# A change to a kernel

A Trainium2 kernel in raw Bass. Each change is traced through the code before it is run; then its result is given, and at the end why.

## The inputs

From the reference program:

~~~python
kernel_name = 'mk_adj_resnorm_d2_adj_r2_d7da6c'
~~~

The reference program's inputs, by name, type and shape:

~~~text
x: float32 [128, 64, 384]
adj: float32 [128, 64, 64]
L0_gnn_wq: float32 [384, 384]
L0_gnn_bq: float32 [384]
L0_gnn_wk: float32 [384, 384]
L0_gnn_bk: float32 [384]
L0_gnn_wv: float32 [384, 384]
L0_gnn_bv: float32 [384]
L0_gnn_wo: float32 [384, 384]
L0_gnn_bo: float32 [384]
L0_gnn_w1: float32 [384, 1536]
L0_gnn_b1: float32 [1536]
L0_gnn_w2: float32 [1536, 384]
L0_gnn_b2: float32 [384]
L0_gnn_alpha1: float32 [384]
L0_gnn_gamma1: float32 [384]
L0_gnn_alpha2: float32 [384]
L0_gnn_gamma2: float32 [384]
L1_gnn_Wq: float32 [384, 384]
L1_gnn_Wk: float32 [384, 384]
L1_gnn_Wv: float32 [384, 384]
L1_gnn_bv: float32 [384]
L1_gnn_Wo: float32 [384, 384]
L1_gnn_bo: float32 [384]
~~~

## The kernel

This version passes the check below. Parts that the changes do not touch are left out, as marked.

~~~python
from contextlib import ExitStack
import concourse.bass as bass
from concourse import mybir
F32 = mybir.dt.float32
F32R = mybir.dt.float32r
ALU = mybir.AluOpType
ACT = mybir.ActivationFunctionType
AX_X = mybir.AxisListType.X
P = 128
GRAPHS, NODES, D = 128, 64, 384
TOKENS = GRAPHS * NODES
TILES = 2
GROUP = TILES * P
GB = GROUP // NODES
NG = TOKENS // GROUP
KT = D // P
H0, H1 = 8, 12
DH0, DH1 = D // H0, D // H1
F = 1536
FC = F // P
FP = FC // 2
# ... lines 22 to 24 left out
SCALE0, SCALE1 = float(DH0) ** -0.5, float(D) ** -0.5
N_TURNED = TILES * P // 32
def head_blocks(heads):
    dh = D // heads
    blocks, span = [], []
    for t in range(KT):
        own = [h for h in range(heads) if h * dh < (t + 1) * P and (h + 1) * dh > t * P]
# ... lines 32 to 40 stand in the diff
def layer0(nc, block, sem, x, xT, adj, w, next_w, x2, x2T, next_x, scratch, shared):
# ... lines 42 to 53 stand in the diff
        attn_W = shared["W"]
        for n in ("wq", "wk", "wv", "wo"):
# ... lines 56 to 67 stand in the diff
        work = sb("a_work", [P, sum(n for _, n in sizes)])
        start = {name: sum(n for _, n in sizes[:i]) for i, (name, _) in enumerate(sizes)}
        v = {name: work[:, start[name]:start[name] + n] for name, n in sizes}
        xt_raw, turned_raw = shared["xt_raw"][:], v["ctx"]
        x_bo, x_res, ctxt, x1, x1_b2, z, blocks = (
# ... lines 73 to 79 stand in the diff
        prob = v["p"].rearrange("p (t c) -> p t c", t=TILES)
        pt = v["pt"].rearrange("p (t c) -> p t c", t=TILES)
        silu = v["silu"].rearrange("p (s c) -> p s c", s=2)
        adj_in = sb("a_adj", [P, TILES, NODES])
        xt = shared["xt"]
        ctx_t = [sb(f"a_ctxt_{s}", [P, KT, GROUP], F32R) for s in ("hi", "lo")]
        x1_t = [sb(f"a_x1t_{s}", [P, KT, GROUP], F32R) for s in ("hi", "lo")]
        with ExitStack() as before:
            hid_stage = [before.enter_context(nc.sbuf_tensor(f"a_hid_stage{i}", [P, RING, 512], F32)) for i in range(2)]
        hid = [sb(f"a_hid_{s}", [P, RING, 512], F32R) for s in ("hi", "lo")]
        smax = sb("a_smax", [P, TILES, H0])
        rden = sb("a_rden", [P, TILES, H0])
        ssq1, ssq2, ssq3 = (sb(f"a_ssq{i}", [P, TILES]) for i in (1, 2, 3))
# ... lines 93 to 98 stand in the diff
        p_stored, pt_loaded, ctx_stored, ctxt_loaded, x1_stored, x1t_loaded = (
            sem(n) for n in ("p_stored", "pt_loaded", "ctx_stored", "ctxt_loaded", "x1_stored", "x1t_loaded"))
        v_swapped = [sem(f"v_swapped{t}") for t in range(TILES)]
        pairs_zeroed, ones_set = sem("pairs_zeroed"), sem("ones_set")
        qk_mm, v_mm, s_mm, pv_mm, o_mm, f1_mm, f2_mm = (
            sem(n) for n in ("qk_mm", "v_mm", "s_mm", "pv_mm", "o_mm", "f1_mm", "f2_mm"))
# ... lines 105 to 112 stand in the diff
                             "mean_done", "x2_done", "res_done"))
        p_turned, ctx_turned, x1_turned, z_turned = (
            sem(n) for n in ("p_turned", "ctx_turned", "x1_turned", "z_turned"))
        half_set, xbo_done, v_kept, rstd1_done, x1b2_done, rstd2_done, rstd3_done, xres_done = (
            sem(n) for n in ("half_set", "xbo_done", "v_kept", "rstd1_done", "x1b2_done",
                             "rstd2_done", "rstd3_done", "xres_done"))
        ms1_done, ms2_done, ms3_done = (sem(f"ms{i}_done") for i in (1, 2, 3))
        SLOT = KT * D
        first_at = [start["q"] + i * SLOT for i in range(3)] + [start["z"]]
# ... lines 122 to 128 stand in the diff
        w1_slots.append(hid_stage[0][:])
        w2_slots = [work[:, start["silu"] + i * D:start["silu"] + (i + 1) * D] for i in range(2)]
        w2_slots += [hid_stage[1][:].rearrange("p r c -> p (r c)")[:, i * D:(i + 1) * D] for i in range(4)]
        w_loaded = [sem(f"w_loaded{i}") for i in range(len(pieces))]
        w1_loaded = [sem(f"w1_loaded{i}") for i in range(len(w1_slots))]
        w2_loaded = [sem(f"w2_loaded{i}") for i in range(len(w2_slots))]
        w1_hi, w1_lo, w2_hi, w2_lo = (sem(n) for n in ("w1_hi", "w1_lo", "w2_hi", "w2_lo"))
        next_loaded = [sem(f"next_loaded{i}") for i in range(4)]
        next_hi, next_lo = sem("next_hi"), sem("next_lo")
        def stage(piece):
            _, _, _, _, k, at = piece
            return work[:, at:at + k * D].rearrange("p (k c) -> p k c", k=k)
        def load_piece(sp, piece, loaded, by_block):
            _, dram, _, t, k, _ = piece
            if by_block:
                rows_of = dram.rearrange("(m k i) c -> m i k c", k=KT, i=32)
                for m in range(4):
# ... lines 146 to 156 stand in the diff
        @block.sync
        def _(sp):
            def load_xt(g):
                wait(sp, xt_lo, g)
                sp.dma_start(xt_raw.rearrange("p (k n) -> p k n", k=KT), xT[g]).then_inc(xt_loaded, 16)
            def load_adj(g):
                wait(sp, biased, TILES * g)
                sp.dma_start(adj_in[:], adj[g]).then_inc(adj_loaded, 16)
            def load_x(g):
                wait(sp, y1_done, TILES * g)
# ... lines 167 to 170 left out
            def swap_v(g, t):
                a, b = TILES * t, TILES * t + 1
                sp.wait_ge(v_kept, TILES * g + t + 1)
                sp.dma_start(v_pairs[64:P, a, VE:2 * VE], v_nat[0:64, t, VE:2 * VE]).then_inc(v_swapped[t], 16)
                sp.dma_start(v_pairs[0:64, b, 0:VE], v_nat[64:P, t, 0:VE]).then_inc(v_swapped[t], 16)
            def store_p(g, t):
                sp.wait_ge(p_turned, TILES * g + t + 1)
                for s in range(P // 32):
                    sp.dma_start(scratch["p"][s, t], prob[32 * s:32 * s + 32, t, :].rearrange("p (u c) -> p u c", u=4)).then_inc(
# ... lines 180 to 190 left out
            def load_ctxt(g):
                sp.wait_ge(ctx_stored, 16 * N_TURNED * (g + 1))
                sp.dma_start(turned_raw, scratch["ctxt"]).then_inc(ctxt_loaded, 16)
# ... lines 194 to 196 left out
            def load_x1t(g):
                sp.wait_ge(x1_stored, 16 * N_TURNED * (g + 1))
                sp.dma_start(x1t_raw(g), scratch["x1t"]).then_inc(x1t_loaded, 16)
# ... lines 200 to 206 left out
            def load_row(dst, name, loaded):
                sp.dma_start(dst[:], w[name].rearrange("(a d) -> a d", a=1).broadcast_to([P, D])).then_inc(loaded, 16)
# ... lines 209 to 211 left out
                sp.dma_start(b1[:], w["b1"]).then_inc(const_loaded, 16)
            def load_late():
                for name in ("alpha2", "gamma2"):
# ... lines 215 to 221 stand in the diff
                rows_of = w["w1"].rearrange("(m k i) c -> m i k c", k=KT, i=32)
                for m in range(4):
                    sp.dma_start(w1_slots[i % len(w1_slots)][32 * m:32 * m + 32],
# ... lines 225 to 231 left out
            def load_next():
                sp.wait_ge(o_mm, TILES * NG)
# ... lines 234 to 243 stand in the diff
            load_adj(0)
            load_xt(1)
            load_piece(sp, pieces[WO], w_loaded[WO], by_block=True)
            for i in range(2):
                load_w1(i)
            def load_next_x():
                sp.wait_ge(xt_lo, NG)
                sp.wait_ge(x2t_stored, 16 * N_TURNED)
                sp.dma_start(xt_raw, next_x).then_inc(shared["next_xt_loaded"], 16)
# ... lines 253 to 318 left out
        def _(pe):
            def mm3(out, lhs, rhs, first, last):
                for n, (a, b) in enumerate(((0, 0), (1, 0), (0, 1))):
                    r = pe.matmul(out, lhs[a], rhs[b], start=first and n == 0, stop=last and n == 2)
                return r
            QK = ((("wk", 1), ("wk", 2)), (("wk", 0), ("wq", 0)), (("wq", 1), ("wq", 2)))
            def qk(g):
                pe.wait_ge(xt_lo, g + 1)
                for u in range(3):
                    if isinstance(g, int) and g == 0:
# ... lines 329 to 334 stand in the diff
                        for k in range(KT):
                            r = mm3(A[u][:, s * GROUP:(s + 1) * GROUP],
                                    [W[n][j][:, k, m * P:(m + 1) * P] for j in range(2)],
                                    [xt[j][:, k, :] for j in range(2)], k == 0, k == KT - 1)
                    r.then_inc(qk_mm, 1)
# ... lines 340 to 349 stand in the diff
                    r = mm3(V_BANK[t][:, 0:D], [xt[j][:, k, t * P:(t + 1) * P] for j in range(2)],
                            [W["wv"][j][:, k, :] for j in range(2)], k == 0, k == KT - 1)
                r.then_inc(v_mm, 1)
            def pv(g, t, new):
# ... lines 354 to 367 stand in the diff
                        vv = v_pairs[:, n, :].rearrange("p (r h c) -> p h r c", r=2, h=H0 // 2)[:, h]
# ... lines 369 to 405 stand in the diff
                    pe.wait_ge(x1t_lo, f + 1)
                if p < 3 and new:
# ... lines 408 to 414 stand in the diff
                        r = mm3(A[p % 3][:, s * GROUP:(s + 1) * GROUP],
# ... lines 416 to 425 stand in the diff
                    for t in range(TILES):
                        c = s * GROUP + t * P
                        r = mm3(ACC[t][:, 0:D], [hid[j][:, p % RING, c:c + P] for j in range(2)],
                                [W["w2"][j][:, 2 * p + s, :] for j in range(2)],
                                p == 0 and s == 0, p == FP - 1 and s == 1)
                r.then_inc(f2_mm, 1)
            def step(g, new=True, nxt=True, back=True, ffn=True):
                b, f = g - 1, g - 2
                if back:
# ... lines 435 to 442 stand in the diff
                    for t in range(TILES):
# ... lines 444 to 460 stand in the diff
                    qk(g + 1)
                    for t in range(TILES):
# ... lines 463 to 474 left out
            step(NG + 1, new=False, nxt=False, back=False)
        @block.scalar
# ... lines 477 to 483 stand in the diff
            def w2_high(which):
                for i in which:
                    act.wait_ge(w2_loaded[i % len(w2_slots)], 16 * (i // len(w2_slots) + 1))
                    act.activation(W["w2"][0][:, i, :], w2_slots[i % len(w2_slots)], ACT.Copy).then_inc(w2_hi, 1)
            def split_x(g):
                act.wait_ge(xt_loaded, 16 * (g + 1))
# ... lines 490 to 506 stand in the diff
                act.wait_ge(v_done, TILES * g + t + 1)
                wait(act, pv_mm, TILES * (g - 1) + t + 1)
                act.activation(v_pairs[0:64, a, 0:VE], v_nat[0:64, t, 0:VE], ACT.Copy)
                act.activation(v_pairs[64:P, b, VE:2 * VE], v_nat[64:P, t, VE:2 * VE], ACT.Copy).then_inc(v_kept, 1)
            def exp(g, t):
                act.wait_ge(shifted, TILES * g + t + 1)
                wait(act, pv_mm, TILES * (g - 1) + t + 1)
                src = prob[:, t, :].rearrange("p (h r q j) -> p r h q j", r=2, q=2, j=32)
                dst = pt[:, t, :].rearrange("p (r q h j) -> p r h q j", r=2, q=2, j=32)
# ... lines 516 to 525 left out
            def ctxt_high(g):
                act.wait_ge(ctxt_loaded, 16 * (g + 1))
                wait(act, o_mm, TILES * g)
                act.activation(ctx_t[0][:].rearrange("p k (n j) -> p k n j", j=32),
                               turned_raw.rearrange("p (n k j) -> p k n j", k=KT, j=32), ACT.Copy).then_inc(ctxt_hi, 1)
# ... lines 531 to 535 left out
            def hidden(f, p):
                act.wait_ge(f1_mm, FP * f + p + 1)
# ... lines 538 to 541 left out
                wait(act, hid_lo, FP * f + p - 1)
# ... lines 543 to 546 left out
                r.then_inc(silu_done, 1)
                act.wait_ge(silu_done, FP * f + p + 1)
                wait(act, f2_mm, FP * f + p + 1 - RING)
                act.activation(hid[0][:, p % RING, :], silu[:, p % 2, :], ACT.Copy).then_inc(hid_hi, 1)
            def square(src, done, out, result, n, t, junk, bias=0.0):
                act.wait_ge(done, n)
                act.activation(junk, src[:, t, :], ACT.Square, bias=bias, scale=ROOT, accum_out=out[:, t:t + 1]).then_inc(result, 1)
            def mean_square(f):
                for t in range(TILES):
                    square(z, y2_done, ssq2, sq2_done, TILES * f + t + 1, t, silu[:, t, 0:D])
            def variance(e):
                for t in range(TILES):
                    square(z, mean_done, ssq3, sq3_done, 2 * (e + 1), t, v["q"][:, t * D:(t + 1) * D], bias=nmean_c[:, t:t + 1])
            split_x(0)
# ... lines 561 to 567 stand in the diff
            def next_x():
                act.wait_ge(shared["next_xt_loaded"], 16)
                act.wait_ge(v_mm, TILES * NG)
                act.activation(xt[0][:].rearrange("p k (n j) -> p k n j", j=32),
                               xt_raw.rearrange("p (n k j) -> p k n j", k=KT, j=32), ACT.Copy).then_inc(shared["next_xt_hi"], 1)
# ... lines 573 to 654 left out
            last["scalar"] = (lambda: mean_square(NG - 1), lambda: variance(NG - 1))
        @block.vector
# ... lines 657 to 664 stand in the diff
                    dve.tensor_tensor(W["w2"][1][:, i, :], w2_slots[i % len(w2_slots)], W["w2"][0][:, i, :].bitcast(F32),
                                      ALU.subtract).then_inc(w2_lo, 1)
            def split_x(g):
                dve.wait_ge(xt_hi, g + 1)
                dve.tensor_tensor(xt[1][:].rearrange("p k n -> p (k n)"), xt_raw,
# ... lines 670 to 681 stand in the diff
                dve.tensor_tensor(dst[1][:].rearrange("p k (n j) -> p k n j", j=32),
                                  raw.rearrange("p (n k j) -> p k n j", k=KT, j=32),
                                  dst[0][:].bitcast(F32).rearrange("p k (n j) -> p k n j", j=32),
                                  ALU.subtract).then_inc(done, 1)
            def take_v(g, t):
# ... lines 687 to 689 left out
                dve.tensor_tensor(v_by_head[:, t, :, :, 0:DH0],
                                  V_BANK[t][:, 0:D].rearrange("p (h r d) -> p h r d", r=2, d=DH0),
                                  bv[:].rearrange("p (h r d) -> p h r d", r=2, d=DH0), ALU.add).then_inc(v_done, 1)
            def hidden_low(f, p):
# ... lines 694 to 709 stand in the diff
                dve.tensor_tensor(s, s, smax[:, t, :].unsqueeze(2).broadcast_to([P, H0, NODES]),
                                  ALU.subtract).then_inc(shifted, 1)
            def turn_p(g, t):
                dve.wait_ge(exp_done, TILES * g + t + 1)
                dve.transpose(prob[:, t, :], pt[:, t, :]).then_inc(p_turned, 1)
            def take_ctx(g, t):
                o = PV_BANK[t][:, 0:2 * VE].rearrange("p (h c) -> p h c", c=VW)
                dve.wait_ge(pv_mm, TILES * g + t + 1)
                dve.reciprocal(rden[:, t, :], o[:, :, DH0]).then_inc(rden_done, 1)
                dve.wait_ge(rden_done, TILES * g + t + 1)
                if t == 0:
                    if not isinstance(g, int) or g > 1:
                        dve.wait_ge(x1t_lo, g)
                dve.tensor_tensor(ctxt[:, t, :].rearrange("p (h c) -> p h c", h=H0), o[:, :, 0:DH0],
                                  rden[:, t, :].unsqueeze(2).broadcast_to([P, H0, DH0]), ALU.mult).then_inc(ctx_done, 1)
            def turn_ctx(g, t):
                dve.wait_ge(ctx_done, TILES * g + t + 1)
# ... lines 727 to 754 left out
            def rms_norm(e):
                dve.wait_ge(rstd2_done, e + 1)
                for t in range(TILES):
                    dve.scalar_tensor_tensor(out=z[:, t, :], in0=z[:, t, :], scalar=rstd2[:, t:t + 1],
                                             in1=rows["alpha2"][:], op0=ALU.mult, op1=ALU.mult).then_inc(z_scaled, 1)
                dve.wait_ge(xres_done, e + 1)
                for t in range(TILES):
                    dve.wait_ge(z_scaled, TILES * e + t + 1)
                    dve.scalar_tensor_tensor(out=z[:, t, :], in0=z[:, t, :], scalar=1.0, in1=x_res[:, t, :], op0=ALU.mult,
                                             op1=ALU.add, accum_out=zsum[:, t:t + 1]).then_inc(z_done, 1)
                dve.wait_ge(z_done, TILES * (e + 1))
                dve.tensor_scalar(nmean[:], zsum[:], -1.0 / D, None, ALU.mult).then_inc(mean_done, 1)
                dve.tensor_scalar(nmean_c[:], zsum[:], -ROOT / D, None, ALU.mult).then_inc(mean_done, 1)
            def layer_norm(e, stored):
                dve.wait_ge(rstd3_done, e + 1)
                for t in range(TILES):
                    dve.tensor_scalar(z[:, t, :], z[:, t, :], nmean[:, t:t + 1], rstd3[:, t:t + 1],
                                      ALU.add, ALU.mult).then_inc(x2_done, 1)
# ... lines 773 to 778 left out
                for t in range(TILES):
                    dve.wait_ge(z_turned, TILES * e + t + 1)
                    dve.tensor_tensor(z[:, t, :], z[:, t, :], shared["bo"][:], ALU.add).then_inc(res_done, 1)
            split_x(0)
            for i in range(WV + 1):
# ... lines 784 to 793 stand in the diff
            take_k(0)
            for t in range(TILES):
                take_v(0, t)
            split_x(1)
            def next_x():
                dve.wait_ge(shared["next_xt_hi"], 1)
                dve.tensor_tensor(xt[1][:].rearrange("p k (n j) -> p k n j", j=32),
                                  xt_raw.rearrange("p (n k j) -> p k n j", k=KT, j=32),
                                  xt[0][:].bitcast(F32).rearrange("p k (n j) -> p k n j", j=32),
                                  ALU.subtract).then_inc(shared["next_xt_lo"], 1)
            def step(g, new=True, nxt=True, back=True, ffn=True, late=True):
                b, f, e = g - 1, g - 2, g - 3
                first, second = new and not back, back and not ffn
                ahead = nxt and isinstance(g, int) and g < 3
                if ahead and not first:
                    split_x(g + 1)
                if back:
                    for t in range(TILES):
                        take_ctx(b, t)
                    for t in range(TILES):
# ... lines 814 to 820 stand in the diff
                    for t in range(TILES):
                        turn_p(g, t)
                if ahead:
                    take_k(g + 1)
                if first:
                    low(pieces[WO], w_hi, WO + 1, w_lo)
# ... lines 827 to 893 left out
        def _(pool):
# ... lines 895 to 966 left out
def layer1(nc, block, sem, x2, x2T, adj, out, shared, last, free):
    VW = DH1 + 1
    VE = H1 // 2 * VW
    S = H1 * NODES
    ROWS = P // DH1
    QK_SCALE = (0.5 * SCALE1) ** 0.5
    with ExitStack() as ctx:
        def sb(name, shape, dt=F32):
            return ctx.enter_context(nc.sbuf_tensor(name, shape, dt))
# ... lines 976 to 979 left out
        V_BANK, PV_BANK, TURN_BANK = (3, 1), (2, 0), (3, 2)
        W = {n: shared["W"][n.lower()] for n in ("Wq", "Wk", "Wv", "Wo")}
        ident = shared["ident"]
# ... lines 983 to 985 left out
        adj_in = sb("b_adj", [P, TILES, NODES])
        v_pairs = sb("b_v_pairs", [P, GB, 2 * VE])
        v_nat = sb("b_v_nat", [P, TILES, 2 * VE])
        v_by_head = v_nat[:].rearrange("p t (r h c) -> p t h r c", r=2, c=VW)
        qk_t = sb("b_qk", [P, 2 * KT, GROUP])
        score, prob, pt = (sb(f"b_{n}", [P, TILES, S]) for n in ("score", "p", "pt"))
# ... lines 992 to 998 left out
        xt_loaded, xt_hi, xt_lo = (shared[n] for n in ("next_xt_loaded", "next_xt_hi", "next_xt_lo"))
        res_loaded, adj_loaded, out_stored = (sem("b_" + n) for n in ("res_loaded", "adj_loaded", "out_stored"))
        v_swapped = [sem(f"b_v_swapped{t}") for t in range(TILES)]
        qk_mm, v_mm, s_mm, pt_mm, pv_mm, ct_mm, o_mm = (sem("b_" + n) for n in (
            "qk_mm", "v_mm", "s_mm", "pt_mm", "pv_mm", "ct_mm", "o_mm"))
        q_done, exp_done, pt_done, ctxt_hi = (sem("b_" + n) for n in ("q_done", "exp_done", "pt_done", "ctxt_hi"))
        k_done, v_done, biased, maxed, magnitude, rden_done, rden_masked, ctx_done, ctxt_lo = (
# ... lines 1006 to 1008 left out
        v_kept, shifted, var_done, rstd_done, shift_done = (
            sem("b_" + n) for n in ("v_kept", "shifted", "var_done", "rstd_done", "shift_done"))
        @block.sync
        def _(sp):
# ... lines 1013 to 1060 left out
        def _(pe):
# ... lines 1062 to 1090 left out
            def scores(g, back):
                pe.wait_ge(q_done, 2 * (g + 1))
                pe.wait_ge(k_done, g + 1)
                if not back:
                    pe.wait_ge(*free["y2_done"])
                if back:
                    pe.wait_ge(pt_done, TILES * g)
                for t in range(TILES):
                    for k in range(KT):
                        for i in range(ROWS):
                            row = slice(32 * i, 32 * i + 32)
                            for s in range(2):
                                nodes = slice((TILES * t + s) * NODES, (TILES * t + s + 1) * NODES)
                                at = (KT * t + k) * NODES
                                r = pe.matmul(four[64 * s:64 * s + 64, i, at:at + NODES], qk_t[row, k, nodes],
                                              qk_t[row, KT + k, nodes], start=True, stop=True, skip_group_check=True)
                r.then_inc(s_mm, 1)
# ... lines 1108 to 1115 left out
            def pv(g, t, front):
# ... lines 1117 to 1121 left out
                for h in range(H1 // 2):
                    for s in range(2):
                        n = TILES * t + s
                        vv = v_pairs[:, n, :].rearrange("p (r h c) -> p h r c", r=2, h=H1 // 2)[:, h]
                        r = pe.matmul(one[PV_BANK[t]][64 * s:64 * s + 64, h * 2 * VW:(h + 1) * 2 * VW].rearrange("p (r c) -> p r c", r=2),
                                      pt[:, t, h * P + 64 * s:h * P + 64 * s + 64], vv, start=True, stop=True,
                                      skip_group_check=True)
# ... lines 1129 to 1180 left out
        def _(act):
# ... lines 1182 to 1186 left out
            def take_q(g, u):
                wait(act, s_mm, g)
                act.wait_ge(qk_mm, 3 * g + u + 1)
                act.activation(qk_t[:, 2 * u:2 * u + 2, :].rearrange("p k n -> p (k n)"), one[QK_BANK[u]][:], ACT.Copy,
                               scale=QK_SCALE).then_inc(q_done, 1)
# ... lines 1192 to 1212 left out
            def norm(g):
                act.wait_ge(shift_done, g + 1)
                wait(act, out_stored, 16 * g)
                for t in range(TILES):
                    act.activation(normed[:, t, :], y[:, t, :], ACT.Identity, bias=ymean[:, t:t + 1],
                                   scale=rstd[:, t:t + 1]).then_inc(out_done, 1)
# ... lines 1219 to 1257 left out
        def _(dve):
# ... lines 1259 to 1276 left out
            def add_adj(g, t):
                if t == 0:
                    dve.wait_ge(s_mm, g + 1)
                    dve.wait_ge(adj_loaded, 16 * (g + 1))
                wait(dve, shifted, TILES * (g - 1) + t + 1)
                dve.tensor_tensor(score[:, t, :].rearrange("p (k i n) -> p k i n", k=KT, i=ROWS),
                                  four[:, :, S // ROWS * t:S // ROWS * (t + 1)].rearrange("p i (k n) -> p k i n", k=KT),
                                  adj_in[:, t, :].unsqueeze(1).unsqueeze(1).broadcast_to([P, KT, ROWS, NODES]),
                                  ALU.add).then_inc(biased, 1)
# ... lines 1286 to 1359 left out
        def _(pool):
            def shift(g, t):
                s, p = (b[:, t, :].rearrange("p (h n) -> p h n", h=H1) for b in (score, prob))
                pool.wait_ge(maxed, TILES * g + t + 1)
                wait(pool, pt_mm, TILES * (g - 1) + t + 1)
                pool.tensor_tensor(p, s, smax[:, t, :].unsqueeze(2).broadcast_to([P, H1, NODES]),
                                   ALU.subtract).then_inc(shifted, 1)
# ... lines 1367 to 1388 left out
def program(nc, a, out):
    x2 = nc.dram_tensor("x2", (TOKENS, D), F32).ap()
    x2T = nc.dram_tensor("x2T", (NG, P, TILES * D), F32).ap()
    p_turned = nc.dram_tensor("p_turned", (P, TILES * H0 * NODES), F32).ap()
    ctx_turned = nc.dram_tensor("ctx_turned", (P, TILES * D), F32).ap()
    x1_turned = nc.dram_tensor("x1_turned", (P, TILES * D), F32).ap()
    def groups(ap):
        return ap.rearrange("(g t p) d -> g p t d", t=TILES, p=P)
    def by_block(ap):
        return ap.rearrange("(m i) (s c) -> s i m c", i=32, c=D // 4)
    xT = a["xT"].rearrange("(k p) (g n) -> g p k n", p=P, n=GROUP)
    scratch = {"pt": p_turned, "p": p_turned.rearrange("(u i) (t s c) -> s t i u c", i=32, t=TILES, s=P // 32),
# ... lines 1401 to 1407 stand in the diff
        def sb(name, shape, dt=F32):
            return ctx.enter_context(nc.sbuf_tensor(name, shape, dt))
        def sem(name):
            return ctx.enter_context(nc.semaphore(name))
        shared = {"W": {n: [sb(f"{n}_{s}", [P, KT, D], F32R) for s in ("hi", "lo")]
                        for n in ("wq", "wk", "wv", "wo")},
                  "ident": sb("ident", [P, P]), "bo": sb("bo_l1", [P, D]),
# ... lines 1415 to 1417 left out
        shared |= {n: sem(n) for n in ("next_xt_loaded", "next_xt_hi", "next_xt_lo")}
        block = ctx.enter_context(nc.Block())
        last, free = layer0(nc, block, sem, groups(a["x"]), xT, groups(a["adj"]), w0, w1, groups(x2),
                            x2T.rearrange("g (m i) (s c) -> g s i m c", i=32, c=D // 4), x2T[0], scratch, shared)
        layer1(nc, block, sem, groups(x2), x2T, groups(a["adj"]), groups(out), shared, last, free)
# ... lines 1423 to 1438 left out
        elif name in ("L0_gnn_bq", "L0_gnn_bk", "L0_gnn_b1"):
# ... lines 1440 to 1454 left out
~~~

## The check

Each version is built for the chip and then run in the instruction-level simulator with its race detector on. The run must end, and the outputs must be finite and agree with the reference within bounds. A version can fail by a data race, a semaphore race, a deadlock, NaN or inf, wrong values, a read of memory that it has not written, or a refusal by the build. The simulator fills memory that was never written with NaN and refuses most reads of bytes that still belong to an earlier tile. The race detector takes semaphore waits and drains, with what follows from them, as order. Queue order serves between TensorE's matmuls and transposes, except in the row-tile case below; on another engine it does not order a compute instruction's write after an earlier compute instruction's read, whatever the distance. It also counts as data races, when nothing orders them, two engines on one PSUM bank and 32-partition quadrant, reads included; two matmuls from different row tiles of one tiling mode into one bank and quadrant; and two Pool instructions in which different Q7 cores both read or both write the same 16 partitions, the cores being counted from each operand's start partition. A wait on an engine's compute instruction covers its earlier compute instructions. Most reads of SBUF or PSUM bytes last written under another tensor's name are refused, padding included.

## Change 1, to the kernel above

~~~diff
--- before.py
+++ after.py
@@ -32,9 +32,8 @@
         span.append((len(blocks), len(blocks) + len(own), own[0]))
         blocks += [(t, h) for h in own]
     return blocks, span
-BLOCKS0, SPAN0 = head_blocks(H0)
+BLOCKS0, _ = head_blocks(H0)
 BLOCKS1, _ = head_blocks(H1)
-NB0 = len(BLOCKS0)
 def wait(eng, sem, value):
     if not isinstance(value, int) or value > 0:
         eng.wait_ge(sem, value)
@@ -42,12 +41,15 @@
     VW = DH0 + 1
     VE = H0 // 2 * VW
     S = H0 * NODES
+    ROWS, WHOLE, PART = 4, 32, DH0 - 32
     with ExitStack() as ctx:
         def sb(name, shape, dt=F32):
             return ctx.enter_context(nc.sbuf_tensor(name, shape, dt))
-        bank = [ctx.enter_context(nc.psum_tensor(f"a_bank{i}", [P, 512], F32)) for i in range(8)]
-        A, B, ACC = bank[0:3], bank[3:6], bank[6:8]
-        V_BANK, PV_BANK, S_BANK, OUT_BANK = (B[0], B[1]), (B[2], B[0]), (B[1], B[2]), (B[0], B[1])
+        A = [ctx.enter_context(nc.psum_tensor(f"a_bank{i}", [P, 512], F32)) for i in range(3)]
+        PV_BANK = (ctx.enter_context(nc.psum_tensor("a_bank3", [P, 512], F32)), A[2])
+        s_banks = ctx.enter_context(nc.psum_tensor("a_banks", [P, ROWS, 512], F32))
+        V_BANK = OUT_BANK = (s_banks[:, 0, :], s_banks[:, 1, :])
+        ACC = (s_banks[:, 2, :], s_banks[:, 3, :])
         wide = {"wq": D, "wk": D, "wv": D, "wo": D, "w1": F, "w2": D}
         tall = {n: FC if n == "w2" else KT for n in wide}
         W = {n: [sb(f"a_{n}_{s}", [P, tall[n], wide[n]], F32R) for s in ("hi", "lo")] for n in ("w1", "w2")}
@@ -56,12 +58,12 @@
             W[n] = attn_W[n]
         rows = {n: sb(f"a_{n}", [P, D]) for n in ("bo", "alpha1", "gamma1", "b2", "alpha2", "gamma2")}
         bv = sb("a_bv", [P, D])
-        mask = sb("a_mask", [P, NB0])
-        kbias = sb("a_kbias", [P, NB0])
+        mask = sb("a_mask", [P, 2])
+        bq_scaled = sb("a_bq_scaled", [P, KT])
         bq, bk, b1 = sb("a_bq", [P, KT]), sb("a_bk", [P, KT]), sb("a_b1", [P, FC])
         half, eps_rms, eps_ln = (shared[n] for n in ("half", "eps_rms", "eps_ln"))
         sizes = [("x_bo", TILES * D), ("x_res", TILES * D),
-                 ("q", KT * GROUP), ("k_blocks", GB * NB0 * NODES), ("v_nat", TILES * 2 * VE),
+                 ("q", KT * GROUP), ("k", 4 * GROUP), ("spare", 6 * GROUP), ("v_nat", TILES * 2 * VE),
                  ("v_pairs", GB * 2 * VE), ("p", TILES * S), ("pt", TILES * S),
                  ("ctx", TILES * D), ("x1", TILES * D), ("x1_b2", TILES * D), ("silu", 2 * 512),
                  ("z", TILES * D), ("blocks", TILES * D)]
@@ -73,7 +75,7 @@
             v[n].rearrange("p (t d) -> p t d", t=TILES) for n in ("x_bo", "x_res", "ctx", "x1", "x1_b2", "z", "blocks"))
         z_blocks = v["p"][:, 0:TILES * D].rearrange("p (t d) -> p t d", t=TILES)
         q = v["q"].rearrange("p (k n) -> p k n", k=KT)
-        k_blocks = v["k_blocks"].rearrange("p (g b n) -> p g b n", g=GB, b=NB0)
+        k_t = v["k"].rearrange("p (b n) -> p b n", b=4)
         v_nat = v["v_nat"].rearrange("p (t c) -> p t c", t=TILES)
         v_by_head = v["v_nat"].rearrange("p (t r h c) -> p t h r c", t=TILES, r=2, c=VW)
         v_pairs = v["v_pairs"].rearrange("p (g c) -> p g c", g=GB)
@@ -93,6 +95,7 @@
         ms1, ms2, ms3 = (sb(f"a_ms{i}", [P, TILES]) for i in (1, 2, 3))
         rstd1, rstd2, rstd3 = (sb(f"a_rstd{i}", [P, TILES]) for i in (1, 2, 3))
         zsum, nmean, nmean_c = (sb(f"a_{n}", [P, TILES]) for n in ("zsum", "nmean", "nmean_c"))
+        bias_placed = sem("bias_placed")
         early_loaded, const_loaded, late_loaded = sem("early_loaded"), sem("const_loaded"), sem("late_loaded")
         xt_loaded, x_loaded, res_loaded, adj_loaded, x2_stored, x2t_stored = (
             sem(n) for n in ("xt_loaded", "x_loaded", "res_loaded", "adj_loaded", "x2_stored", "x2t_stored"))
@@ -105,8 +108,8 @@
         w_hi, xt_hi, q_done, x1t_hi, silu_done, hid_hi, exp_done, pt_done, ctxt_hi, sq1_done, sq2_done, sq3_done = (
             sem(n) for n in ("w_hi", "xt_hi", "q_done", "x1t_hi", "silu_done", "hid_hi", "exp_done",
                              "pt_done", "ctxt_hi", "sq1_done", "sq2_done", "sq3_done"))
-        w_lo, kbias_set, xt_lo, k_done, x1t_lo, v_done, hid_lo, biased, maxed, shifted, rden_done, ctx_done = (
-            sem(n) for n in ("w_lo", "kbias_set", "xt_lo", "k_done", "x1t_lo", "v_done", "hid_lo", "biased", "maxed",
+        w_lo, bias_set, xt_lo, k_done, x1t_lo, v_done, hid_lo, biased, maxed, shifted, rden_done, ctx_done = (
+            sem(n) for n in ("w_lo", "bias_set", "xt_lo", "k_done", "x1t_lo", "v_done", "hid_lo", "biased", "maxed",
                              "shifted", "rden_done", "ctx_done"))
         ctxt_lo, y1_done, x1_scaled, x1_done, y2_done, z_scaled, z_done, mean_done, x2_done, res_done = (
             sem(n) for n in ("ctxt_lo", "y1_done", "x1_scaled", "x1_done", "y2_done", "z_scaled", "z_done",
@@ -122,7 +125,7 @@
         pieces = [("wk", w["wk"], attn_W["wk"], k, 1, first_at[0] + k * D) for k in range(KT)]
         pieces += [(n, w[n], attn_W[n], 0, KT, first_at[i + 1]) for i, n in enumerate(("wq", "wv", "wo"))]
         WK, WQ, WV, WO = range(KT - 1, KT + 3)
-        next_pieces = [(n, next_w[m], attn_W[n], 0, KT, start["k_blocks"] + i * SLOT)
+        next_pieces = [(n, next_w[m], attn_W[n], 0, KT, start["k"] + i * SLOT)
                        for i, (n, m) in enumerate(zip(("wq", "wk", "wv", "wo"), ("Wq", "Wk", "Wv", "Wo")))]
         N_W1 = F // 512
         w1_slots = [work[:, start[n]:start[n] + KT * 512].rearrange("p (k c) -> p k c", k=KT) for n in ("x1", "x_bo")]
@@ -146,11 +149,17 @@
                     sp.dma_start(stage(piece)[32 * m:32 * m + 32], rows_of[m]).then_inc(loaded, 16)
             else:
                 sp.dma_start(stage(piece), dram.rearrange("(t p) c -> p t c", p=P)[:, t:t + k]).then_inc(loaded, 16)
+        def by_head(ap, m, natural):
+            if not natural:
+                return ap[:, :, m * P:(m + 1) * P].rearrange("p k (a c) -> p k a c", c=WHOLE if m < 2 else PART)
+            if m < 2:
+                return ap.rearrange("p k (i y) -> p k i y", y=2 * DH0)[:, :, :, m * DH0:m * DH0 + WHOLE]
+            return ap.rearrange("p k (h y) -> p k h y", y=DH0)[:, :, :, WHOLE:DH0]
         def halves(piece, s):
             _, _, dst, t, k, _ = piece
             return dst[s][:, t:t + k, :]
-        N_EARLY = 3 + 2
-        N_CONST, N_LATE = 4, 5
+        N_EARLY = 2 * KT + 1 + 2
+        N_CONST, N_LATE = 4, 4
         last = {}
         def x1t_raw(g):
             return v["z"] if isinstance(g, int) and g == 0 else turned_raw
@@ -215,7 +224,6 @@
                     load_row(rows[name], name, late_loaded)
                 for name in ("bo", "bv"):
                     load_row(shared[name], name + "1", late_loaded)
-                sp.dma_start(shared["ident"][:], w["ident"]).then_inc(late_loaded, 16)
             def load_w1(i):
                 if i >= len(w1_slots):
                     sp.wait_ge(w1_lo, i - len(w1_slots) + 1)
@@ -234,10 +242,19 @@
                 for i, piece in enumerate(next_pieces):
                     load_piece(sp, piece, next_loaded[i], by_block=i < 3)
             load_xt(0)
-            for i in range(WQ + 1):
+            load_piece(sp, pieces[0], w_loaded[0], by_block=False)
+            for name in ("bq", "bk"):
+                sp.dma_start(scratch[name].rearrange("(k p) -> p k", p=P), w[name],
+                             allow_slow_non_contiguous=True).then_inc(bias_placed, 16)
+            for i in range(1, WQ + 1):
                 load_piece(sp, pieces[i], w_loaded[i], by_block=False)
-            for dst, name in ((bq, "bq"), (bk, "bk"), (mask, "mask0")):
-                sp.dma_start(dst[:], w[name]).then_inc(early_loaded, 16)
+            sp.dma_start(shared["ident"][:], w["ident"]).then_inc(early_loaded, 16)
+            sp.wait_ge(bias_placed, 32)
+            for dst, name in ((bq, "bq"), (bk, "bk")):
+                pairs = scratch[name].rearrange("(i y) -> i y", y=2 * DH0)
+                each = scratch[name].rearrange("(h y) -> h y", y=DH0)
+                for m, part in enumerate((pairs[:, 0:WHOLE], pairs[:, DH0:DH0 + WHOLE], each[:, WHOLE:DH0])):
+                    sp.dma_start(dst[:, m:m + 1], part).then_inc(early_loaded, 16)
             load_piece(sp, pieces[WV], w_loaded[WV], by_block=False)
             load_row(bv, "bv", early_loaded)
             load_row(rows["bo"], "bo", early_loaded)
@@ -329,6 +346,8 @@
                         pe.wait_ge(w_lo, WK + 1 if u == 0 else WQ + 1)
                     elif isinstance(g, int) and g < 4:
                         pe.wait_ge(*((k_done, g) if u == 0 else (q_done, 2 * (g - 1) + u)))
+                        if u == 2:
+                            wait(pe, ctx_done, TILES * (g - 1))
                     else:
                         pe.wait_ge(silu_done, FP * (g - 3) + 4 + u)
                     for s, (n, m) in enumerate(QK[u]):
@@ -340,10 +359,8 @@
             def values(g, t):
                 if isinstance(g, int) and g == 0:
                     pe.wait_ge(w_lo, WV + 1)
-                elif isinstance(g, int) and g == 1:
-                    pe.wait_ge(*((v_done, 1) if t == 0 else (biased, 1)))
                 elif isinstance(g, int) and g < 4:
-                    pe.wait_ge(*((ctx_done, TILES * (g - 1)) if t == 0 else (biased, TILES * (g - 1) + 1)))
+                    pe.wait_ge(biased, TILES * g)
                 else:
                     pe.wait_ge(y1_done, TILES * (g - 2) + t + 1)
                 for k in range(KT):
@@ -354,14 +371,8 @@
                 pe.wait_ge(pt_done, TILES * g + t + 1)
                 pe.wait_ge(v_swapped[t], 32 * (g + 1))
                 pe.wait_ge(v_kept, TILES * g + t + 1)
-                if t == 0:
-                    pe.wait_ge(biased, TILES * (g + 1))
-                elif new:
-                    pe.wait_ge(v_done, TILES * (g + 1) + 1)
-                    if isinstance(g, int) and g < 3:
-                        wait(pe, y1_done, TILES * g)
-                else:
-                    pe.wait_ge(y1_done, TILES * g)
+                if t == 1:
+                    pe.wait_ge(*((q_done, 2 * (g + 2)) if new else (silu_done, FP * (g - 1))))
                 for h in range(H0 // 2):
                     for s in range(2):
                         n = TILES * t + s
@@ -369,37 +380,38 @@
                         r = pe.matmul(PV_BANK[t][64 * s:64 * s + 64, h * 2 * VW:(h + 1) * 2 * VW].rearrange("p (r c) -> p r c", r=2),
                                       pt[:, t, s * 256 + h * 64:s * 256 + h * 64 + 64], vv, start=True, stop=True, skip_group_check=True)
                 r.then_inc(pv_mm, 1)
-            def scores(g, t, back):
-                if t == 0:
-                    pe.wait_ge(q_done, 2 * (g + 1))
-                    pe.wait_ge(k_done, g + 1)
-                    pe.wait_ge(v_done, TILES * (g + 1))
-                elif back:
-                    pe.wait_ge(ctx_done, TILES * (g - 1) + 1)
-                for k in range(KT):
-                    b0, b1_, h = SPAN0[k]
-                    for s in range(2):
-                        n = TILES * t + s
-                        r = pe.matmul(S_BANK[t][64 * s:64 * s + 64, h * NODES:(h + b1_ - b0) * NODES],
-                                      q[:, k, n * NODES:(n + 1) * NODES],
-                                      k_blocks[:, n, b0:b1_, :].rearrange("p b n -> p (b n)"),
-                                      start=k == 0, stop=k == KT - 1, skip_group_check=True)
+            def scores(g):
+                pe.wait_ge(q_done, 2 * (g + 1))
+                pe.wait_ge(k_done, g + 1)
+                pe.wait_ge(v_done, TILES * (g + 1))
+                if not isinstance(g, int) or g > 2:
+                    pe.wait_ge(y2_done, TILES * (g - 2))
+                if isinstance(g, int) and 1 < g < 4:
+                    pe.wait_ge(y1_done, TILES * (g - 1))
+                for t in range(TILES):
+                    for m in (2, 0, 1):
+                        for i in range(ROWS):
+                            row = slice(WHOLE * i, WHOLE * i + WHOLE)
+                            for s in range(2):
+                                nodes = slice((TILES * t + s) * NODES, (TILES * t + s + 1) * NODES)
+                                at, n = (P * t, 2) if m == 2 else (P * t + NODES * m, 1)
+                                r = pe.matmul(s_banks[64 * s:64 * s + 64, i, at:at + n * NODES].rearrange("p (e n) -> p e n", e=n),
+                                              q[row, m, nodes], k_t[row, m:m + n, nodes],
+                                              start=m == 2, stop=m < 2, skip_group_check=True)
                 r.then_inc(s_mm, 1)
             def attn_out(g, t, new):
                 if isinstance(g, int) and g == 0:
                     pe.wait_ge(w_lo, WO + 1)
                 if t == 0:
                     pe.wait_ge(ctxt_lo, g + 1)
-                    pe.wait_ge(ctx_done, TILES * (g + 1))
                     if isinstance(g, int) and g < 2:
                         pe.wait_ge(v_done, TILES * (g + 3))
-                elif new:
-                    pe.wait_ge(biased, TILES * (g + 1) + 1)
+                    pe.wait_ge(*((biased, TILES * (g + 2)) if new else (y1_done, TILES * g)))
                 for k in range(KT):
                     r = mm3(OUT_BANK[t][:, 0:D], [ctx_t[j][:, k, t * P:(t + 1) * P] for j in range(2)],
                             [W["wo"][j][:, k, :] for j in range(2)], k == 0, k == KT - 1)
                 r.then_inc(o_mm, 1)
-            def ffn1(f, p, new):
+            def ffn1(f, p, new, back):
                 if p == 0:
                     if isinstance(f, int) and f == 0:
                         pe.wait_ge(w1_lo, N_W1)
@@ -408,7 +420,9 @@
                     n = 1 if isinstance(f, int) and f == 0 else 0
                     pe.wait_ge(*((k_done, f + 3 + n) if p == 0 else (q_done, 2 * (f + 2 + n) + p)))
                 else:
-                    pe.wait_ge(silu_done, FP * f + p - 2)
+                    wait(pe, silu_done, FP * f + p - 2)
+                if p == 2 and back:
+                    pe.wait_ge(ctx_done, TILES * (f + 2))
                 for s in range(2):
                     m = 2 * p + s
                     for k in range(KT):
@@ -416,10 +430,13 @@
                                 [W["w1"][j][:, k, m * P:(m + 1) * P] for j in range(2)],
                                 [x1_t[j][:, k, :] for j in range(2)], k == 0, k == KT - 1)
                 r.then_inc(f1_mm, 1)
-            def ffn2(f, p):
+            def ffn2(f, p, new=False):
                 pe.wait_ge(hid_lo, FP * f + p + 1)
                 if p == 0:
-                    wait(pe, y2_done, TILES * f)
+                    if new:
+                        pe.wait_ge(biased, TILES * (f + 3))
+                    else:
+                        wait(pe, y2_done, TILES * f)
                     if isinstance(f, int) and f == 0:
                         pe.wait_ge(w2_lo, FC)
                 for s in range(2):
@@ -435,8 +452,7 @@
                     for t in range(TILES):
                         pv(b, t, new)
                 if new:
-                    for t in range(TILES):
-                        scores(g, t, back)
+                    scores(g)
                 ahead = nxt and isinstance(g, int) and g < 3
                 if ahead:
                     qk(g + 1)
@@ -444,17 +460,17 @@
                         values(g + 1, t)
                 if ffn:
                     for p in range(3):
-                        ffn1(f, p, new)
-                    ffn2(f, 0)
-                    ffn1(f, 3, new)
+                        ffn1(f, p, new, back)
+                    ffn2(f, 0, new)
+                    ffn1(f, 3, new, back)
                     ffn2(f, 1)
                 if back:
                     for t in range(TILES):
                         attn_out(b, t, new)
                 if ffn:
-                    ffn1(f, 4, new)
+                    ffn1(f, 4, new, back)
                     ffn2(f, 2)
-                    ffn1(f, 5, new)
+                    ffn1(f, 5, new, back)
                     for p in range(3, FP):
                         ffn2(f, p)
                 if nxt and not ahead:
@@ -477,7 +493,12 @@
         def _(act):
             def high(piece, loaded, count, done):
                 act.wait_ge(loaded, count)
-                act.activation(halves(piece, 0), stage(piece), ACT.Copy).then_inc(done, 1)
+                if piece[1] is w["wq"] or piece[1] is w["wk"]:
+                    for m in range(KT):
+                        r = act.activation(by_head(halves(piece, 0), m, False), by_head(stage(piece), m, True), ACT.Copy)
+                    r.then_inc(done, 1)
+                else:
+                    act.activation(halves(piece, 0), stage(piece), ACT.Copy).then_inc(done, 1)
             def w1_high(i):
                 act.wait_ge(w1_loaded[i % len(w1_slots)], 64 * (i // len(w1_slots) + 1))
                 act.activation(W["w1"][0][:, :, 512 * i:512 * i + 512], w1_slots[i % len(w1_slots)], ACT.Copy).then_inc(w1_hi, 1)
@@ -490,17 +511,16 @@
                 wait(act, v_mm, TILES * g)
                 act.activation(xt[0][:].rearrange("p k n -> p (k n)"), xt_raw, ACT.Copy).then_inc(xt_hi, 1)
             def take_q(g, u):
-                wait(act, s_mm, TILES * g)
+                wait(act, s_mm, g)
                 act.wait_ge(qk_mm, 3 * g + u + 1)
                 if u == 1:
-                    for b in range(*SPAN0[0][:2]):
-                        act.activation(k_blocks[:, :, b, :], A[1][:, 0:GROUP].rearrange("p (g n) -> p g n", g=GB),
-                                       ACT.Identity, bias=kbias[:, b:b + 1], scale=mask[:, b:b + 1])
-                    act.activation(q[:, 0, :], A[1][:, GROUP:2 * GROUP], ACT.Identity, bias=bq[:, 0:1]).then_inc(q_done, 1)
+                    act.activation(k_t[:, 0, :], A[1][:, 0:GROUP], ACT.Identity, bias=bk[:, 0:1])
+                    act.activation(q[:, 0, :], A[1][:, GROUP:2 * GROUP], ACT.Identity, bias=bq_scaled[:, 0:1],
+                                   scale=SCALE0).then_inc(q_done, 1)
                 else:
                     for m in range(2):
                         r = act.activation(q[:, m + 1, :], A[2][:, m * GROUP:(m + 1) * GROUP], ACT.Identity,
-                                           bias=bq[:, m + 1:m + 2])
+                                           bias=bq_scaled[:, m + 1:m + 2], scale=SCALE0)
                     r.then_inc(q_done, 1)
             def keep_v(g, t):
                 a, b = TILES * t, TILES * t + 1
@@ -561,7 +581,7 @@
             for i in range(WV + 1):
                 high(pieces[i], w_loaded[i], 16, w_hi)
             act.wait_ge(early_loaded, 16 * N_EARLY)
-            act.wait_ge(kbias_set, 1)
+            act.wait_ge(bias_set, 1)
             for u in (1, 2):
                 take_q(0, u)
             split_x(1)
@@ -657,8 +677,14 @@
         def _(dve):
             def low(piece, hi, count, done):
                 dve.wait_ge(hi, count)
-                dve.tensor_tensor(halves(piece, 1), stage(piece),
-                                  halves(piece, 0).bitcast(F32), ALU.subtract).then_inc(done, 1)
+                if piece[1] is w["wq"] or piece[1] is w["wk"]:
+                    for m in range(KT):
+                        r = dve.tensor_tensor(by_head(halves(piece, 1), m, False), by_head(stage(piece), m, True),
+                                              by_head(halves(piece, 0).bitcast(F32), m, False), ALU.subtract)
+                    r.then_inc(done, 1)
+                else:
+                    dve.tensor_tensor(halves(piece, 1), stage(piece),
+                                      halves(piece, 0).bitcast(F32), ALU.subtract).then_inc(done, 1)
             def w2_low(which):
                 for i in which:
                     dve.wait_ge(w2_hi, i + 1)
@@ -670,12 +696,11 @@
                                   xt[0][:].bitcast(F32).rearrange("p k n -> p (k n)"), ALU.subtract).then_inc(xt_lo, 1)
             def take_k(g):
                 dve.wait_ge(qk_mm, 3 * g + 1)
-                wait(dve, s_mm, TILES * g)
-                for k in (1, 2):
-                    for b in range(*SPAN0[k][:2]):
-                        r = dve.tensor_scalar(k_blocks[:, :, b, :],
-                                              A[0][:, (k - 1) * GROUP:k * GROUP].rearrange("p (g n) -> p g n", g=GB),
-                                              bk[:, k:k + 1], mask[:, b:b + 1], ALU.add, ALU.mult)
+                wait(dve, s_mm, g)
+                dve.tensor_scalar(k_t[:, 1, :], A[0][:, 0:GROUP], bk[:, 1:2], None, ALU.add)
+                for e in range(2):
+                    r = dve.tensor_scalar(k_t[:, 2 + e, :], A[0][:, GROUP:2 * GROUP], bk[:, 2:3], mask[:, e:e + 1],
+                                          ALU.add, ALU.mult)
                 r.then_inc(k_done, 1)
             def turned_low(dst, raw, hi, done, n):
                 dve.wait_ge(hi, n)
@@ -694,16 +719,18 @@
                 dve.wait_ge(hid_hi, FP * f + p + 1)
                 dve.tensor_tensor(hid[1][:, p % RING, :], silu[:, p % 2, :], hid[0][:, p % RING, :].bitcast(F32),
                                   ALU.subtract).then_inc(hid_lo, 1)
-            def soften(g, t):
-                s = prob[:, t, :].rearrange("p (h n) -> p h n", h=H0)
-                dve.wait_ge(s_mm, TILES * g + t + 1)
+            def add_adj(g, t):
                 if t == 0:
+                    dve.wait_ge(s_mm, g + 1)
                     dve.wait_ge(adj_loaded, 16 * (g + 1))
                     wait(dve, pt_done, TILES * g)
                     wait(dve, x2t_stored, 16 * N_TURNED * (g - 3))
-                dve.scalar_tensor_tensor(out=s, in0=S_BANK[t][:, :].rearrange("p (h n) -> p h n", h=H0), scalar=SCALE0,
-                                         in1=adj_in[:, t, :].unsqueeze(1).broadcast_to([P, H0, NODES]),
-                                         op0=ALU.mult, op1=ALU.add).then_inc(biased, 1)
+                dve.tensor_tensor(prob[:, t, :].rearrange("p (i e n) -> p i e n", i=ROWS, e=2),
+                                  s_banks[:, :, P * t:P * t + P].rearrange("p i (e n) -> p i e n", e=2),
+                                  adj_in[:, t, :].unsqueeze(1).unsqueeze(1).broadcast_to([P, ROWS, 2, NODES]),
+                                  ALU.add).then_inc(biased, 1)
+            def shift(g, t):
+                s = prob[:, t, :].rearrange("p (h n) -> p h n", h=H0)
                 dve.wait_ge(biased, TILES * g + t + 1)
                 dve.tensor_reduce(smax[:, t, :], s, AX_X, ALU.max).then_inc(maxed, 1)
                 dve.wait_ge(maxed, TILES * g + t + 1)
@@ -784,10 +811,9 @@
                 low(pieces[i], w_hi, i + 1, w_lo)
             dve.wait_ge(early_loaded, 16 * N_EARLY)
             dve.wait_ge(w_lo, WV + 1)
-            for k in range(KT):
-                b0, b1_, _h = SPAN0[k]
-                r = dve.tensor_scalar(kbias[:, b0:b1_], mask[:, b0:b1_], bk[:, k:k + 1], None, ALU.mult)
-            r.then_inc(kbias_set, 1)
+            dve.tensor_reduce(mask[:], shared["ident"][:].rearrange("p (i e c) -> p e i c", e=2, c=PART),
+                              mybir.AxisListType.XY, ALU.add)
+            dve.tensor_scalar(bq_scaled[:], bq[:], SCALE0, None, ALU.mult).then_inc(bias_set, 1)
             for t in range(TILES):
                 r = dve.memset(v_by_head[:, t, :, :, DH0:VW], 1.0)
             r.then_inc(ones_set, 1)
@@ -814,7 +840,9 @@
                         turn_ctx(b, t)
                 if new:
                     for t in range(TILES):
-                        soften(g, t)
+                        add_adj(g, t)
+                    for t in range(TILES):
+                        shift(g, t)
                 if ffn and not ahead:
                     hidden_low(f, 0)
                 if new:
@@ -1401,7 +1429,8 @@
                "ctxt": ctx_turned, "ctx": by_block(ctx_turned), "x1t": x1_turned, "x1": by_block(x1_turned)}
     w0 = {n: a[f"L0_gnn_{n}"] for n in ("wq", "bq", "wk", "bk", "wv", "bv", "wo", "bo", "w1", "b1", "w2", "b2",
                                         "alpha1", "gamma1", "alpha2", "gamma2")}
-    w0 |= {"ident": a["ident"], "mask0": a["mask0"]}
+    w0 |= {"ident": a["ident"]}
+    scratch |= {n: nc.dram_tensor(f"{n}_by_row", (D,), F32).ap() for n in ("bq", "bk")}
     w1 = {n: a[f"L1_gnn_{n}"] for n in ("Wq", "Wk", "Wv", "Wo")}
     w0 |= {"bv1": a["L1_gnn_bv"], "bo1": a["L1_gnn_bo"]}
     with ExitStack() as ctx:
~~~

### Trace

1. Hunks in order.
- Helpers: `NB0` goes. PSUM becomes `A` (3 banks), `a_bank3`, and the four-bank `s_banks`. `PV_BANK` is (a_bank3, A[2]), `V_BANK = OUT_BANK` is s_banks 0 and 1, and `ACC` is s_banks 2 and 3.
- `mask` becomes [P,2], `kbias` becomes `bq_scaled` [P,3], and `k_blocks` becomes `k` plus `spare`.
- Semaphores: `bias_placed` is new and `kbias_set` becomes `bias_set`.
- `by_head` permutes the wq/wk columns. N_EARLY is 9 and N_LATE is 4. The ident load moves early, and the biases go through DRAM scratch.
- PE: waits in qk, values, pv, scores, attn_out, ffn1 and ffn2 change. `s_mm` now counts one per group.
- ACT: `high` and `take_q`. DVE: `low`, `take_k`, `add_adj`/`shift`, and mask and bias preparation.

2. Space. PSUM is 3+1+4 = 8 banks. In `work`, 4·256 + 6·256 = 2560 floats replace GB·NB0·64 = 4·10·64 = 2560, so later starts stay put. The small tensors shrink.

3. Column order. For m<2, destination 128m+32a+c takes natural 96a+48m+c, the first 32 columns of head 2a+m. For m=2, 256+16h+c takes 48h+32+c. The bias DMAs use `pairs[:, 0:32]`, `pairs[:, 48:80]` and `each[:, 32:48]`, the same order. `low` uses the same views as `high`. `piece[1] is w["wq"]` is true only for layer 0 pieces.

4. Scores arithmetic. Row group i of m=2 holds the 16-row tails of heads 2i and 2i+1. `k_t[:,2+e]` is masked by e and written to columns (e n). m=0 adds head 2i at offset 0, and m=1 adds head 2i+1 at offset 64. The mask reduces ident columns 32i+16e+c over i and c, giving 1 where (p//16)%2 = e. q is (x+bq)·SCALE0 through `scale=SCALE0` and `bq_scaled`, k carries its bias unscaled, and adj is added unscaled. `prob` has head 2i+e at its usual place, so `exp` still fits.

5. Accumulation bits. The Trainium skill's PSUM page says a start clears the whole bank on the written quadrants. In bank i, half s, the order is m=2 (start, 128 columns), then m=0 and m=1 onto set columns. The t=1 start clears bits of t=0, whose sums are already complete. Each row tile i writes only bank i, so no two row tiles share a bank here. One operand pair spans 32 partitions starting at 0, 32, 64 or 96.

6. Do scores overwrite an unread bank? `v_done` 2(g+1) frees V. For OUT: at g=2,3, `y1_done` 2(g-1) is waited explicitly; at g≥4, values(g,1) has already waited 2(g-2)+2 = 2(g-1). For ACC, from g=3 `y2_done` 2(g-2) covers f=g-3. All closed.

7. Who writes s_banks after scores? values(arg≤3) waits `biased` 2·arg, which is add_adj(arg-1) on both tiles. attn_out(b) waits `biased` 2(b+2) = 2(g+1), and for b=0,1 also `v_done` 2(b+3), which is 6 and 8, matching the values(2), values(3) issued ahead. values(arg≥4) follows attn_out and waits its y1. ffn2(f,0) with new waits `biased` 2(f+3) = 2(g+1). In the last steps, attn_out(31) waits `y1_done` 62, and ffn2 falls back to y2.

8. A[2] is shared with PV. pv(b,1) waits `q_done` 2(b+2), the copy of qk(g). At g=3, however, ffn1(0,5) wrote A[2] after qk(3). Is that read ordered? ffn2(0,5) earlier waited `hid_lo` 6, which follows `hid_hi` and `silu_done` 6. Closed. At step NG, `silu_done` 6(b-1) covers f=NG-3. After pv: qk(2) u=2 waits `ctx_done` 2, qk(3) waits 4, and ffn1 p=2 waits 2(f+2) = 2g. Later qk(g+1) sits behind ffn1. Closed.

9. a_bank3: pv(b,0) must follow take_ctx(b-1,0). attn_out(b-1) waited `ctxt_lo` b, which descends from ctx stores, turn_ctx and `ctx_done`. Closed.

10. Counts of `s_mm`: take_q and take_k wait g, and add_adj waits g+1, one increment per group. At g=0 the wait vanishes, as no scores ran earlier. Early DMAs: ident 1, bq 3, bk 3, bv 1, bo 1 = 9. Late: alpha2, gamma2, bo, bv = 4. The scratch write is awaited by `bias_placed` 32 before the reads.

11. Deadlock. scores(2) and scores(3) wait y1 of group 0 and 1. The old pv waited the same counts before the same take_ctx, so DVE reaches them earlier. The y2 of g-3 must come before add_adj(g) on DVE. Those lines are left out, although rms_norm(g-3) belongs to step g. `q_done` in pv(b,1) is needed by scores(g) right after it. No printed cycle appears.

12. add_adj operands: PSUM [P,4,2,64], adj broadcast to the same shape, and prob in SBUF. There is one PSUM input, fp32, and three free dims. The adj reload waits both `biased`. `pt_done` 2g precedes the overwrite of both prob tiles. shift waits `biased` and then `maxed`.

13. Is `mask` ordered between its DVE writer and take_k(0)? The writer is the tensor_reduce. After it come the `bq_scaled` op, two memsets, a wait on `qk_mm` 1 (which does not follow from bias_set) and the k_t[:,1] op, and only then the reads of `mask[:, e:e+1]`. No semaphore covers it. This is a read after a write, not a write after a read. The Trainium skill's VectorE page measured stale scalars for adjacent ops and says one intervening DVE op removes this. Here four stand between. On silicon the value arrives. The detector's stated distance-independent case is a write after a read. This place stays the main risk for a race.

14. Bias DMA shapes: [4,32] or [8,16] into [128,1]. Both hold 128 elements in order, and every last dim is contiguous. The Trainium skill does not say whether unequal shapes are accepted, so a small build risk remains.

15. Layer 1 takes over the banks. Its scores wait y2_done, later than the last OUT read, and bank 3 is now last read by take_ctx, earlier than before. The other handover waits are left out.

16. Weighing. Bank handovers, counts and arithmetic close. Open are the unsemaphored `mask` read (possible race), the reshaping bias DMAs (possible refusal) and the unseen y2 place. The riskiest new access is scores over all four banks, closed by the `v_done`, `y1_done` and `y2_done` waits in `scores`. The forecast is a pass, with the mask read as the likeliest exception.

Verdict before the run: it passes the check (chance of passing: 66 in 100).

### Result

The version failed with a data race.

~~~text
RaceCondition: Single-core race (core 0)
READ(a_mask) without proper synchronization with prior op WRITE(a_mask) which is DVE instruction #15, but this READ is only synchronized with DVE instructions through #14.
Prior Instruction I-3540 : DVE TensorReduce wait:S[w_lo]>=5 out=[dt.float32@a_mask_set:[[2, 128], [1, 2]]] in=[dt.float32@ident_set:[[128, 128], [16, 2], [32, 4], [1, 16]]] op=AluOpType.add axis=AxisListType.XY 
Current Instruction I-3546 : DVE TensorScalarPtr out=[dt.float32@a_work_set+2816:[[14128, 128], [1, 256]]] in=[dt.float32@a_bank0_set+256:[[512, 128], [1, 256]], dt.float32@a_bk_set+2:[[3, 128], [1, 1]], dt.float32@a_mask_set:[[2, 128], [1, 1]]] op0=AluOpType.add reverse0=False op1=AluOpType.mult reverse1=False apply_transpose=False is_tensor_scalar_addr=False is_scalar_tensor_tensor=False is_tensor_tensor_scan=False negate_second_output=False 
~~~

## Trying a fix

Step 13 named this fault. I-3540, DVE instruction #15, is the `tensor_reduce` that writes `a_mask`; I-3546 is the first `mask[:, e:e+1]` read in `take_k(0)`, ordered only through #14. DVE never waits on `bias_set`, whose increment follows the reduce.

~~~diff
--- before.py
+++ after.py
@@ -815,4 +815,5 @@
                               mybir.AxisListType.XY, ALU.add)
             dve.tensor_scalar(bq_scaled[:], bq[:], SCALE0, None, ALU.mult).then_inc(bias_set, 1)
+            dve.wait_ge(bias_set, 1)
             for t in range(TILES):
                 r = dve.memset(v_by_head[:, t, :, :, DH0:VW], 1.0)
~~~

The wait covers the `bq_scaled` instruction and the `tensor_reduce` before it, so both masked reads in `take_k(0)` and all later ones are ordered. `bias_set` reaches 1 through an instruction already issued, so no deadlock arises, and no count or space total changes. The race stopped the run early; a bank handover or a layer 1 wait resting on left-out lines could still fail. The traced handovers close, which favours a pass. Chance of passing: 80 in 100.

The patched version passed the check.

The run confirms that one DVE wait on `bias_set` orders the reduce before the `mask` reads, and that no second fault was hidden; the patched version was not run on a chip. It cures the race with real order and keeps the whole change. Standing right after `bq_scaled`, the wait also holds back the two `dve.memset` calls, which do not read `mask`; just before `take_k(0)` it would free them.

## Why change 1 failed

The deciding rule comes from the check and the message: on DVE, queue order does not order a read after a write, whatever ops stand between. Before the change `mask` came by DMA, and `early_loaded` protected it.

On a chip (not run), the VectorE page measured stale scalars only for consecutive ops and says one intervening DVE op removes them. Here `bq_scaled`, two memsets and the `k_t[:, 1, :]` op stand between, so only the checker objects, as far as that measurement reaches.

The trace in hindsight. Step 13 found the exact pair, wrote "No semaphore covers it", and then left it as a mere risk. It leaned on the chip measurement about one intervening DVE op and on the check naming "a write after an earlier read" as distance-independent, and so left room for a read after a write to be accepted at a distance. The check says that the detector takes semaphore waits and drains, with what follows from them, as order, and that queue order serves between TensorE's matmuls and transposes, except in the row-tile case. Four intervening ops are neither a wait nor a drain. The printed code also showed the habit: `rden_done`, `biased` and `maxed` are each waited on by DVE itself before it reads its own results. Step 13 should have closed as a certain race.

Step 16 called this read only a possible race and forecast a pass, although it named the read as the likeliest exception. Step 14's doubt about the bias DMAs was unfounded as far as the build goes: the version was built, and the patched version keeps them and passes.

To carry over. When a DVE operand that a DMA used to load, under a DMA semaphore, is instead computed on DVE, check that its new writer, or a later DVE compute instruction before the read, increments a semaphore and that DVE waits for it, or for something that follows from it, before the read, or that a drain stands between. For this race detector, intervening DVE ops do not replace that wait or drain, even where the chip measurement finds them enough.
